# A change to a kernel

A Trainium2 kernel in raw Bass. Each change is traced through the code before it is run; then its result is given, and at the end why.

## The inputs

From the reference program:

~~~python
kernel_name = 'mk_adj_preln_d2_adj_r2_2c888b'
_drawn_inputs = setup_inputs
def setup_inputs(seed: int=0):
    np.random.seed(seed)
    _w = jnp.asarray
    def _rec_inputs():
        import jax
        import jax.numpy as jnp
        _gk = jax.random.key(seed)
        x = -0.001003 + 1 * jax.random.normal(jax.random.fold_in(_gk, 1), (6144, 128), jnp.float32)
        _a = jax.random.bernoulli(jax.random.fold_in(_gk, 2), 0.000325521, (6144, 6144))
        adj = _a.astype(jnp.int32)
        return (x, adj)
    x, adj = _rec_inputs()
    def _L0_gnn_setup():
        import jax, jax.numpy as jnp
        import numpy as np
        M = 6144
        N = 6144
        D = 128
        TEMPERATURE = 0.07
        NEG_PAD = jnp.float32(-2 ** 32 + 1)
        key = jax.random.key(seed)
        k1, k2, k3, k4 = jax.random.split(key, 4)
        xx_anchor = jax.random.normal(k1, (M, D), dtype=jnp.float32)
        inp = jax.random.normal(k2, (N, D), dtype=jnp.float32)
        adj = (jax.random.uniform(k3, (M, N)) < 0.002).astype(jnp.int32)
        limit = jnp.sqrt(6.0 / (D + D)).astype(jnp.float32)
        weight = jax.random.uniform(k4, (D, D), minval=-limit, maxval=limit, dtype=jnp.float32)
        return {'xx_anchor': xx_anchor, 'input': inp, 'adj': adj, 'weight': weight}
    _L0_gnn_all = _L0_gnn_setup()
    _L0_gnn_in = {k: v for k, v in _L0_gnn_all.items() if k in ('input', 'weight')}
    del _L0_gnn_all
    def _L1_gnn_setup():
        import jax, jax.numpy as jnp
        import numpy as np
        N = 4096
        IN = 128
        OUT = 128
        THR = 0.0001
        ALPHA = 0.2
        NEG = -1000000000.0
        key = jax.random.key(seed)
        k1, k2, k3, k4 = jax.random.split(key, 4)
        inp = jax.random.normal(k1, (N, IN), jnp.float32)
        W = jax.random.normal(k2, (IN, OUT), jnp.float32) * (1.414 * np.sqrt(2.0 / (IN + OUT)))
        a = jax.random.normal(k3, (2 * OUT, 1), jnp.float32) * (1.414 * np.sqrt(2.0 / (2 * OUT + 1)))
        adj = jax.random.randint(k4, (N, N), 0, 2, jnp.int32)
        return {'input': inp, 'W': W, 'a': a, 'adj': adj, 'M': N}
    _L1_gnn_all = _L1_gnn_setup()
    _L1_gnn_in = {k: v for k, v in _L1_gnn_all.items() if k in ('W', 'a')}
    del _L1_gnn_all
    return {'x': x, 'adj': adj, 'L0_gnn_input': _L0_gnn_in['input'], 'L0_gnn_weight': _L0_gnn_in['weight'], 'L1_gnn_W': _L1_gnn_in['W'], 'L1_gnn_a': _L1_gnn_in['a']}
def setup_inputs(seed=0):
    import zlib
    import numpy as np
    out = dict(_drawn_inputs(seed))
    spreads = {}
    factors = {}
    for name, (base, spread) in spreads.items():
        noise = np.random.default_rng([zlib.crc32(name.encode()), seed]).standard_normal(out[name].shape)
        drawn = base * np.exp(spread * noise) if base else spread * noise
        out[name] = jnp.asarray(drawn.astype(out[name].dtype))
    for name, factor in factors.items():
        out[name] = (out[name] * factor).astype(out[name].dtype)
    return out
~~~

## The kernel

This version passes the check below. Parts that the changes do not touch are left out, as marked.

~~~python
import concourse.bass as bass
from concourse import mybir
import itertools
from contextlib import ExitStack
F32 = mybir.dt.float32
BF16 = mybir.dt.bfloat16
I32 = mybir.dt.int32
U32 = mybir.dt.uint32
U8 = mybir.dt.uint8
F8 = mybir.dt.float8e4
ALU = mybir.AluOpType
ACT = mybir.ActivationFunctionType
# ... lines 13 to 44 left out
def dense_path(nc, x, adj, inp, w0, w1, a, out):
    N, D = x.shape
    T = N // P
    C = 512
    NC = N // C
    Q = C // P
# ... lines 51 to 54 left out
    with ExitStack() as ctx:
# ... lines 56 to 159 left out
        def attention(layer):
# ... lines 161 to 170 left out
            with nc.Block() as block:
# ... lines 172 to 267 left out
                def _(pe):
                    def mix(c):
                        for q in range(Q):
                            k = c * Q + q
# ... lines 272 to 275 left out
                    with pe.Fori(0, T) as t:
# ... lines 277 to 292 left out
                        for c in range(NC):
                            if c >= 2:
                                pe.wait_ge(turned_kept, t * NC + (c - 1))
                            for q in range(Q):
                                k = c * Q + q
# ... lines 298 to 358 left out
def fast_path(nc, x, adj, inp, w0, w1, a, out, overflow):
    N, D = x.shape
    T = N // P
    B = 4
    SIZES = [B] * (T // B)
    PART = 16
    NB = len(SIZES)
    FROM = [sum(SIZES[:b]) for b in range(NB)]
    FOLD = 512
    BLOCKS = N // FOLD
    G = 3
# ... lines 370 to 379 left out
    FEW = 4
# ... lines 381 to 388 left out
    Q = 8
    NQ = T // Q
    QG = Q * G
# ... lines 392 to 395 left out
    def rows_of(tensor, b, start=0):
        t0, size = FROM[b] - start, SIZES[b]
        return tensor[t0 * P:(t0 + size) * P, :].rearrange("(p j) d -> p j d", j=size)
    def table_of(b):
        g = FROM[b] * P // THIRD
        return rows_of(tables[g], b, g * THIRD // P)
    def last_of(g):
        return max(b for b in range(NB) if FROM[b] * P < (g + 1) * THIRD)
    ctx = ExitStack()
    with ctx:
# ... lines 406 to 423 left out
        idx_near = sb("idx_near", [P, T, G], U32)
# ... lines 425 to 524 left out
        signed, folded, keys_used = sem("signed"), sem("folded"), sem("keys_used")
# ... lines 526 to 543 left out
        def tiles(b):
            return bass.ds(FROM[b], SIZES[b])
        def edges(b):
            return bass.ds(FROM[b] * G, SIZES[b] * G)
# ... lines 548 to 567 left out
        sel = [b[:, 0:QG * RW].rearrange("p (t g c s) -> p t g c s", t=Q, g=G, c=PIECES) for b in (
# ... lines 569 to 572 left out
        sc2, vm2, ex2 = (cand_w[:, i * Q * SLOTS:(i + 1) * Q * SLOTS].rearrange("p (t s) -> p t s", s=SLOTS)
                         for i in range(3))
        pk, pk_w = (above_w[:, i * Q * 3:(i + 1) * Q * 3].rearrange("p (t k) -> p t k", k=3) for i in range(2))
        pk3 = above_w[:, 48:48 + Q * PK // 2].bitcast(BF16).rearrange("p (t k) -> p t k", k=PK)
# ... lines 577 to 579 left out
        nval, sm2 = code_f[:, 80:80 + Q], code_f[:, 96:96 + Q]
        RPARTS = [sum((SIZES[k] * G + 3) // 4 for k in range(b)) for b in range(NB + 1)]
# ... lines 582 to 586 left out
        def halves(j):
            return [b for b in range(NB) if FROM[b] // B == j]
        def rows4(j):
            return bass.ds(j * B, B)
        def rows8(i):
            return bass.ds(i * Q, Q)
        def edges8(i):
            return bass.ds(i * QG, QG)
        with nc.Block() as block:
            @block.sync
            def _(sp):
# ... lines 598 to 600 left out
                for n in range(NB):
                    for u in range(SIZES[n]):
                        for third in range(G):
                            load = (FROM[n] + u) * G + third
# ... lines 605 to 626 left out
                def own(j):
                    for b in halves(j):
                        at = FROM[b] - j * B
# ... lines 630 to 637 left out
                    for b in halves(j):
                        sp.dma_start(rows_of(out, b), x_all[:, tiles(b), :]).then_inc(out_stored, 16)
                sp.wait_ge(out_stored, 16 * NB)
            @block.gpsimd
            def _(pool):
                link = Chain(pool, pool_chain)
                pool.memset(half_c[:], -0.5)
                pool.memset(bits[:], 0.0)
                pool.memset(key_one[:], 0.0)
                link(pool.memset(key_add[:], 0.0))
                for b in range(BLOCKS):
                    last = pool.affine_select(out=bits[:, b, :], in_=bits[:, b, :], compare_op=ALU.not_equal,
                                       fill=float(FOLD // 2 << b), base=0, pattern=[[-1, P]], channel_multiplier=1)
                link(last)
                link(pool.memset(key_one[0:1, :], 1.0))
                link(pool.memset(key_one[32:33, :], 1.0))
                link(pool.memset(key_add[0:1, :], float(FOLD // 2 << BLOCKS)))
                pool.iota(key_add[32:33, :], pattern=[[1, FOLD]], base=-(FOLD // 2), channel_multiplier=0,
                          allow_small_or_imprecise_dtypes=True).then_inc(key_const, 1)
                pool.wait_ge(key_const, 1)
                pool.memset(ident[:], 0.0)
                pool.memset(tri_lt[:], 1.0)
                pool.memset(tri_le[:], 1.0)
                pool.memset(ones[:], 1.0)
                pool.memset(a_sb[:, 2:3], 1.0)
                pool.memset(cum[:, G, :], 0.0)
                pool.memset(hs[:], 0.0)
                pool.memset(step_of[:], 0.0)
                link(pool.memset(zero_c[:], 0.0))
                pool.affine_select(out=ident[:], in_=ident[:], compare_op=ALU.not_equal, fill=1.0, base=0,
                                   pattern=[[-1, P]], channel_multiplier=1)
                link(pool.affine_select(out=step_of[:], in_=step_of[:], compare_op=ALU.not_equal, fill=1.0, base=0,
                                        pattern=[[-1, P]], channel_multiplier=1))
                pool.affine_select(out=step_of[:], in_=step_of[:], compare_op=ALU.not_equal, fill=-1.0, base=1,
                                   pattern=[[-1, P]], channel_multiplier=1)
                pool.affine_select(out=tri_lt[:], in_=tri_lt[:], compare_op=ALU.is_gt, fill=0.0, base=0,
                                   pattern=[[1, P]], channel_multiplier=-1)
                pool.affine_select(out=tri_le[:], in_=tri_le[:], compare_op=ALU.is_ge, fill=0.0, base=0,
                                   pattern=[[1, P]], channel_multiplier=-1)
                pool.iota(iota_b[:], pattern=[[1, P]], base=0, channel_multiplier=0,
                          allow_small_or_imprecise_dtypes=True)
                pool.iota(spare_row[:], pattern=[[1, B], [THIRD, G]], base=1, channel_multiplier=15,
                          allow_small_or_imprecise_dtypes=True)
                pool.iota(slot_of[:], pattern=[[0, BG], [-1, SLOTS]], base=0, channel_multiplier=1,
                          allow_small_or_imprecise_dtypes=True).then_inc(pool_const, 1)
                pool.wait_ge(pool_const, 1)
                link.reset()
                def neighbours(b, first, last):
                    pool.wait_ge(idx_r, b + 1)
                    if b < NB - 1:
                        wait(pool, att_r, b - 1)
                    for e in range(first, last):
                        at = FROM[b] * G + e
                        pool.indirect_dma_start(
                            out=x_of(b)[:, e, :], out_offset=None, in_=inp,
                            in_offset=bass.IndirectOffsetOnAxis(ap=idx_all[:, at:at + 1], axis=0)
                        ).then_inc(X_r[b], 16)
                def scale_mean(b):
                    if b == 0:
                        pool.wait_ge(mean_kept, 1)
                    pool.wait_ge(empty_r, b + 1)
                    size = SIZES[b]
                    link(pool.tensor_tensor(mean_w[:, 0:size], mean_b[:].unsqueeze(1).broadcast_to([P, size, D]),
                                            empty_all[:, tiles(b)].unsqueeze(2).broadcast_to([P, size, D]), ALU.mult))
                def add_mean(b):
                    pool.wait_ge(hx_r, b + 1)
                    pool.tensor_tensor(x_all[:, tiles(b), :], x_all[:, tiles(b), :], mean_w[:, 0:SIZES[b]], ALU.add
                                       ).then_inc(mean_added, 1)
                    pool.wait_ge(mean_added, b + 1)
                def pause():
                    for _ in range(2):
                        link(pool.memset(mean_w[:], 0.0))
                def records(g, first, last):
                    for t in range(first, last):
                        pool.indirect_dma_start(
                            out=E[g][:, t, :], out_offset=None, in_=tables[g],
                            in_offset=bass.IndirectOffsetOnAxis(ap=idx_near[:, t, g:g + 1], axis=0)
                        ).then_inc(E_r[g][t // Q], 16)
                        if t % FEW == FEW - 1:
                            pause()
# ... lines 718 to 724 stand in the diff
                        scale_mean(n - 2)
                        add_mean(n - 2)
                    neighbours(n - 1, BG // 2, BG)
# ... lines 728 to 754 stand in the diff
                act.wait_ge(key_const, 1)
                def convert(n, c):
                    load = FROM[n] * G + c
                    act.wait_ge(adj_loaded[load % RING], (load // RING + 1) * 16)
                    wait(act, folded, load - RING + 1)
                    nc.scalar.activation(sign[:, load % RING, :], ring[:, load % RING, :], ACT.Sign, bias=half_c[:],
                                         scale=1.0).then_inc(signed, 1)
                def hidden_x(b):
                    act.wait_ge(ln_x_r, (FROM[b] + SIZES[b] - 1) // PART + 1)
                    wait(act, hx_turned, b)
                    for t in range(SIZES[b]):
                        tile = FROM[b] + t
                        last = nc.scalar.activation(hx[:, t, :], x_all[:, tile, :], ACT.Relu,
                                                    bias=shift_x[:, tile:tile + 1], scale=rstd_x[:, tile:tile + 1])
                    last.then_inc(hx_r, 1)
                def keep_turned_x(b):
                    act.wait_ge(hx_turned, b + 1)
                    wait(act, g_made, b)
                    nc.scalar.copy(hx_t[:, 0:SIZES[b]], cols(W0, b)).then_inc(hx_kept, 1)
                def keep_high(b):
                    act.wait_ge(g_made, b + 1)
                    wait(act, spread_r, FROM[b])
                    nc.scalar.copy(g3[:, 0, 0:SIZES[b]], cols(W0, b)).then_inc(g_high, 1)
                def keep_R(b):
                    for i in range(0, SIZES[b] * G, 4):
                        width = min(4, SIZES[b] * G - i)
                        act.wait_ge(R_made, RPARTS[b] + i // 4 + 1)
                        nc.scalar.copy(R_all[:, bass.ds(FROM[b] * G + i, width), :],
                                       one_hot_bank(i // 4)[:, 0:width * P].rearrange("p (e r) -> p e r", r=P),
                                       saturate=False).then_inc(R_r, 1)
                def keep_RT(b):
                    for i in range(0, SIZES[b] * G, 4):
                        width = min(4, SIZES[b] * G - i)
                        act.wait_ge(RT_made, RPARTS[b] + i // 4 + 1)
                        nc.scalar.copy(RT_all[:, bass.ds(FROM[b] * G + i, width), :],
                                       one_hot_bank(parts_of(b) + i // 4)[:, 0:width * P].rearrange("p (e r) -> p e r", r=P),
                                       saturate=False).then_inc(RT_r, 1)
                def keep_h(b):
                    act.wait_ge(h_r, b + 1)
                    wait(act, table_stored[b % 2], 16 * (b // 2))
                    nc.scalar.copy(hs[:, b % 2, 0:SIZES[b], 0:D], cols(W1, b)).then_inc(h_kept, 1)
                def exponent(b):
                    act.wait_ge(centred, b + 1)
                    nc.scalar.activation(ex[:, 0:SIZES[b]], sc[:, 0:SIZES[b]], ACT.Exp, bias=zero_c[:],
                                         scale=1.0 / TEMPERATURE).then_inc(ex_r, 1)
                def exponent_of_edges(b):
                    act.wait_ge(d_r, b + 1)
                    nc.scalar.activation(x_e[:, 0:SIZES[b] * G], d_e[:, 0:SIZES[b] * G], ACT.Exp, bias=zero_c[:],
                                         scale=1.0 / TEMPERATURE).then_inc(exp_e_r, 1)
                def hidden(b):
                    act.wait_ge(ln_r, b + 1)
                    wait(act, hid_turned, b)
                    for t in range(SIZES[b]):
                        last = nc.scalar.activation(hid[:, t, :], x_all[:, FROM[b] + t, :], ACT.Relu,
                                                    bias=shift[:, t:t + 1], scale=rstd[:, t:t + 1])
                    last.then_inc(hid_r, 1)
                def keep_turned(b):
                    act.wait_ge(hid_turned, b + 1)
                    wait(act, h_r, b)
                    nc.scalar.copy(hid_t[:, 0:SIZES[b]], cols(W1, b)).then_inc(hid_kept, 1)
                for n in range(NB + 5):
                    b1, b2, b3, b4 = n - 1, n - 2, n - 3, n - 4
                    loads = iter(range(SIZES[n] * G if n < NB else 0))
                    def more(count):
                        for c in itertools.islice(loads, count):
                            convert(n, c)
                    if 0 <= b3 < NB:
                        exponent(b3)
                    more(1)
                    if 0 <= b4 < NB:
                        hidden(b4)
                    more(2)
                    if 0 <= b3 < NB:
                        exponent_of_edges(b3)
                    if 0 <= b4 < NB:
                        keep_turned(b4)
                    more(1)
                    if 0 <= b1 < NB:
                        hidden_x(b1)
                    if 0 <= b4 < NB:
# ... lines 835 to 874 left out
            def _(dve):
# ... lines 876 to 884 left out
                def find(b, u):
                    tile = FROM[b] + u
                    dve.wait_ge(folded, G * (tile + 1))
# ... lines 888 to 891 left out
                def decode(b):
                    q, size = b % 2, SIZES[b]
                    w = size * NKEY
                    dve.wait_ge(keys_used, FROM[b] + size)
# ... lines 896 to 977 left out
                def score(b):
                    n_e = SIZES[b] * G
                    dve.wait_ge(X_r[b], n_e * 16)
                    for t in range(SIZES[b]):
                        dve.wait_ge(spread_r, FROM[b] + t + 1)
# ... lines 983 to 986 left out
                def pieces_of_scores(b):
                    n_e = SIZES[b] * G
                    s, parts = s_e[:, b % 2, 0:n_e], s3[:, 0:n_e]
                    dve.wait_ge(spread_used, FROM[b] + SIZES[b])
# ... lines 991 to 1052 left out
                def add_attention(b):
# ... lines 1054 to 1056 left out
                    for t in range(SIZES[b]):
                        last = nc.vector.bn_stats(stats[:, t, :], x_all[:, FROM[b] + t, :])
# ... lines 1059 to 1130 left out
                def take(i):
                    for g in range(G):
                        dve.wait_ge(E_r[g][i], Q * 16)
                        pieces = E[g][:, rows8(i), D:D + 2].bitcast(BF16)[:, :, 0:PIECES]
                        last = tt(sel[i % 2][:, :, g], ohs_all[:, edges8(i), :].rearrange("p (t g) s -> p t g s", g=G)[:, :, g, :]
                                  .unsqueeze(2).broadcast_to([P, Q, PIECES, SLOTS]),
                                  pieces.unsqueeze(3).broadcast_to([P, Q, PIECES, SLOTS]), ALU.mult)
                    last.then_inc(take_r, 1)
                    dve.wait_ge(take_r, i + 1)
                def centre2(i):
                    dve.wait_ge(rows2_r, i + 1)
                    link(nc.vector.reduce_sum(sc2, S2[i % 2][:, 0:Q * RW].rearrange("p (t c s) -> p t s c", t=Q, c=PIECES), AX))
                    link(tt(sc2, sc2, src_all[:, rows8(i)].unsqueeze(2).broadcast_to([P, Q, SLOTS]), ALU.add))
# ... lines 1144 to 1148 left out
                    tt(sc2, sc2, pk[:, :, 1:2].broadcast_to([P, Q, SLOTS]), ALU.subtract).then_inc(cen2, 1)
# ... lines 1150 to 1183 left out
                def add_own(j):
                    dve.wait_ge(att2_r, j + 1)
                    dve.wait_ge(h2_r[j % 2], 16 * sum(len(halves(k)) for k in range(j % 2, j + 1, 2)))
# ... lines 1187 to 1217 left out
            def _(pe):
                mm, tr = nc.tensor.matmul, nc.tensor.transpose
                pe.wait_ge(key_const, 1)
                def fold(n, c):
                    tile, third = FROM[n] + c // G, c % G
# ... lines 1223 to 1232 left out
                    last.then_inc(folded, 1)
                def spread(b, t):
# ... lines 1235 to 1237 left out
                    wait(pe, spread_used, FROM[b] + t // 3)
                    for g in range(G):
                        for c in range(PIECES):
                            last = mm(spread_bank(t)[:, g * P:(g + 1) * P], R_all[:, (FROM[b] + t) * G + g, :],
# ... lines 1242 to 1251 left out
                def make_R(b):
                    pe.wait_ge(below_r, b + 1)
                    wait(pe, spread_used, FROM[b])
# ... lines 1255 to 1272 left out
                def edges_lists(b):
                    pe.wait_ge(R_r, RPARTS[b + 1])
                    pe.wait_ge(lists3_r, b + 1)
                    for t in range(SIZES[b]):
                        for g in range(G):
                            e = t * G + g
                            last = mm(SA[:, e * LW:(e + 1) * LW], R_all[:, FROM[b] * G + e, :],
                                      lists3[:, b % 2, t, g, 0:LW], start=True, stop=True)
                    last.then_inc(lists_r, 1)
                def rows(b):
                    pe.wait_ge(so_r, b + 1)
                    pe.wait_ge(RT_r, RPARTS[b + 1])
                    for t in range(SIZES[b]):
                        for g in range(G):
                            e = t * G + g
                            last = mm(SB[:, t * RW:(t + 1) * RW], RT_all[:, FROM[b] * G + e, :],
                                      pick3[:, e].rearrange("p c s -> p (c s)"), start=(g == 0), stop=(g == G - 1))
                    last.then_inc(rows_r, 1)
                def edge_shares(b):
                    pe.wait_ge(p_r, b + 1)
                    for t in range(SIZES[b]):
                        for g in range(G):
                            e = t * G + g
                            at = B * RW + e * 2 * PIECES
                            last = mm(SB[:, at:at + 2 * PIECES], R_all[:, FROM[b] * G + e, :],
# ... lines 1298 to 1309 left out
                def turn_hx(b):
                    pe.wait_ge(hx_r, b + 1)
                    wait(pe, g3_r, b)
                    wait(pe, spread_used, FROM[b])
# ... lines 1314 to 1388 left out
                def rows2(i):
                    pe.wait_ge(take_r, i + 1)
                    wait(pe, cen2, i - 1)
                    for t in range(Q):
                        for g in range(G):
                            last = mm(S2[i % 2][:, t * RW:(t + 1) * RW], RT_all[:, (i * Q + t) * G + g, :],
                                      sel[i % 2][:, t, g].rearrange("p c s -> p (c s)"), start=(g == 0), stop=(g == G - 1))
                    last.then_inc(rows2_r, 1)
                def edge_shares2(i):
                    pe.wait_ge(pk_r, i + 1)
                    for t in range(Q):
# ... lines 1400 to 1443 left out
~~~

## The check

Each version is built for the chip and then run in the instruction-level simulator with its race detector on. The run must end, and the outputs must be finite and agree with the reference within bounds. A version can fail by a data race, a semaphore race, a deadlock, NaN or inf, wrong values, a read of memory that it has not written, or a refusal by the build. The simulator fills memory that was never written with NaN and refuses most reads of bytes that still belong to an earlier tile.

## Change 1, to the kernel above

~~~diff
--- before.py
+++ after.py
@@ -718,7 +718,8 @@
                 def third_stored(g):
                     for q in range(2):
                         pool.wait_ge(table_stored[q], 16 * len(range(q, last_of(g) + 1, 2)))
-                EARLY = 8
+                EARLY = 7
+                EARLY_GROUPS = [3, 3, 3, 2]
                 for n in range(1, NB):
                     neighbours(n - 1, 0, BG // 2)
                     if n >= 2:
@@ -728,27 +729,28 @@
                     if n == EARLY:
                         pool.wait_ge(inp_summed, 1)
                         third_stored(0)
-                    if n >= EARLY:
-                        for k in range(3):
-                            first = 12 * (n - EARLY) + 4 * k
-                            if first + 4 <= FROM[n]:
-                                pool.wait_ge(folded, min((FROM[n] + SIZES[n]) * G + 2 * k + 2, T * G))
-                                records(0, first, first + 4)
-                pool.wait_ge(folded, T * G)
+                    if EARLY <= n < EARLY + len(EARLY_GROUPS):
+                        for k in range(EARLY_GROUPS[n - EARLY]):
+                            first = FEW * (sum(EARLY_GROUPS[:n - EARLY]) + k)
+                            pool.wait_ge(folded, (FROM[n] + SIZES[n]) * G + 2 * k + 2)
+                            records(0, first, first + FEW)
                 scale_mean(NB - 2)
                 add_mean(NB - 2)
                 third_stored(1)
-                records(1, 0, 2 * Q)
+                pool.wait_ge(folded, T * G)
+                records(1, 0, 3 * FEW)
                 neighbours(NB - 1, 0, BG // 2)
                 scale_mean(NB - 1)
                 add_mean(NB - 1)
                 neighbours(NB - 1, BG // 2, BG)
-                records(1, 2 * Q, 5 * Q)
+                records(1, 3 * FEW, 4 * Q)
                 records(0, FROM[NB - 1], T)
                 third_stored(2)
                 records(2, 0, 2 * Q)
+                records(1, 4 * Q, 5 * Q)
+                records(2, 2 * Q, 4 * Q)
                 records(1, 5 * Q, T)
-                records(2, 2 * Q, T)
+                records(2, 4 * Q, T)
             @block.scalar
             def _(act):
                 link = Chain(act, act_chain)
~~~

### Trace

1. The diff, hunk by hunk.
   - `EARLY` goes from 8 to 7, and `EARLY_GROUPS = [3, 3, 3, 2]` is new. This moves the pool waits on `inp_summed` and `table_stored` to n=7.
   - The early `records(0, ...)` loop gets new trips. It touches `idx_near`, `E[0]`, `tables[0]`, `E_r[0]`, `folded` and `mean_w` (through `pause`).
   - The wait `folded >= T * G` moves below `scale_mean`/`add_mean(NB - 2)` and `third_stored(1)`.
   - The `E[1]` gathers are cut at 12, 32, 40 and 48 instead of 16, 40 and 48.
   - The `E[2]` gathers are cut at 16, 32 and 48, interleaved with `E[1]`.

2. Constants. N=6144 and P=128 give T=48. B=4 gives NB=12 and FROM[b]=4b. G=3, Q=8, NQ=6, FEW=4 and T*G=144. THIRD is defined in omitted lines; three tables over N rows with `idx_near[..., g]` suggest 2048. Then `last_of` is 3, 7 and 11.

3. Coverage of `E[0]`. The new first is `FEW * (sum(EARLY_GROUPS[:n - EARLY]) + k)`.
   - n=7: 0, 4, 8.
   - n=8: 12, 16, 20.
   - n=9: 24, 28, 32.
   - n=10: 36, 40.
   - Tiles 0..43 are therefore gathered early, and `records(0, FROM[NB - 1], T)` adds 44..47. Each `E_r[0][i]` gets 8 increments of 16, which is 128, matching `dve.wait_ge(E_r[g][i], Q * 16)`. No tile is missed or doubled.

4. Coverage of `E[1]` and `E[2]`. `E[1]` is 0..12, 12..32, 32..40, 40..48. `E[2]` is 0..16, 16..32, 32..48. Both are complete, with 128 per `E_r` semaphore. The cut at 12 falls inside group 1, but `take(1)` waits for all 128, so a partial group is never consumed.

5. The `folded` targets with the `min` gone. n=7: 98, 100, 102. n=8: 110, 112, 114. n=9: 122, 124, 126. n=10: 134, 136. The largest is 136, below 144, so none is unreachable by count. The old n=8, 9 and 10 trips used the same formula, with `neighbours(n - 1, ...)` already issued.

6. Can n=7 deadlock on `folded >= 102`? Those are loads 96..101, the first six of block 8. At that point pool has issued `neighbours(6)` and `add_mean(5)`. The old n=8 trip waited for 114, the first six of block 9, with `neighbours(7)` and `add_mean(6)` issued. Every block number is shifted by one, so the dependence of ACT step n+1 on pool work has the same shape. Its visible parts, `exponent(b3)`, `hidden(b4)`, `exponent_of_edges(b3)`, `keep_turned(b4)` and `hidden_x(b1)`, are all relative to n. No new cycle appears in the printed lines.

7. Can n=7 deadlock in `third_stored(0)`? It needs `table_stored[0] >= 32` and `table_stored[1] >= 32`, so blocks 0..3 must be stored. Block 3 is b4 of ACT step 7. Its later stages use gathers of block 3, and the step's newest gather can be that of block 6, already issued. The kernel reaches `third_stored(1)` with `neighbours(10)` issued and block 7 needed, the same gap of three blocks. Two things differ: `add_mean(10)` has also been issued there, and in the old order all adjacency folds are done. At n=7, `mean_added` is 6, beyond block 3. The sync engine's table stores sit in omitted lines 605 to 626, so their position against the loads cannot be fully checked. Nothing printed requires pool's n=8 work first.

8. `inp_summed` at n=7. `scale_mean(0)` at n=2 already waited for `mean_kept`. A mean of the input would follow its sum, although the incrementing lines are omitted. The wait is retained before the first `E[0]` write, so any guard it gives over storage is kept.

9. Do the `E[1]` writes still follow the last fold? The sequence is now `third_stored(1)`, `pool.wait_ge(folded, T * G)`, `records(1, 0, 3 * FEW)`. The wait is still ahead of the first `E[1]` write. What moved above it is `scale_mean(10)`, `add_mean(10)` and a wait. `scale_mean` waits on `empty_r` and `add_mean` on `hx_r >= 11`, so their operands have their own guards. Closed by the wait line.

10. `mean_w` is cleared by `pause` and used by `scale_mean` and `add_mean`. At n=7 the pauses come after `add_mean(5)`, which ends with `pool.wait_ge(mean_added, b + 1)`. Each memset goes through `link`, and `scale_mean(6)` writes afterwards. Near the tail, `pause` never falls between `scale_mean` and `add_mean`. The Trainium skill's GPSIMD reference warns that consecutive Pool instructions are no barrier between cores; the waits and links cover this use.

11. Are the `idx_near` columns ready? Pool trip n waits `idx_r >= n` inside `neighbours(n - 1, ...)`, covering blocks up to n-1. The old test `first + 4 <= FROM[n]` kept the gather inside that range. New n=7 ends at 12 <= 28, n=8 at 24 <= 32, n=9 at 36 <= 36. At n=10 the group 36..39 is block 9 and is covered, but 40..43 is block 10, while only `idx_r >= 10` has been waited for. The old bound is exceeded here.

12. Does `folded >= 136` supply the missing order? It covers loads 0..135, so it includes load 135, the fourth of block 11. On ACT that load is converted by the second `more(1)` of step 11, after `exponent(8)` waited for `centred >= 9` and `exponent_of_edges(8)` waited for `d_r >= 9`. Both are semaphores that follow vector work on block 8. ACT is strict FIFO, so convert 135 cannot precede those waits. If the vector loop places block 8's centring in its step 11, after `decode(10)` in step 10, the write of `idx_near` comes first in the vector queue and the order is transitive. The vector loop and the exact `idx_near` write are omitted, so printed lines do not establish this. ACT's stagger of three blocks makes it the natural arrangement, but the closure is conditional.

13. Moving `E[1]` 32..40 behind `third_stored(2)` only delays it. `E[2]` still starts after `third_stored(2)`, so all twelve table stores have landed by then. `take(0)` needs `E[2]` 0..8, issued before the delayed parts. Between the tail gathers behind `third_stored(2)` the code waits only in `pause`, for Pool's own memsets, so the reorder cannot stall itself. Operands and shapes are unchanged.

14. Weighing. Counts, coverage and guards for `E`, `tables` and `mean_w` hold. The riskiest new access is the gather reading `idx_near` for tiles 40..43 at n=10. It is protected only by `pool.wait_ge(folded, (FROM[n] + SIZES[n]) * G + 2 * k + 2)` at 136, through the ACT waits on block 8 ahead of load 135. If that chain does not reach `decode(10)`, a data race would be met first. A stall in `third_stored(0)` ranks below it. The forecast leans to a pass, with the race as the main alternative.

Verdict before the run: it passes the check (chance of passing: 64 in 100).

### Result

The version read memory that it had not written, or went out of bounds.

~~~text
RuntimeError: Attempt to read data for sbuf tensor idx_near (id: 14) accessed memory that's uninitialized
~~~

## Trying a fix

Step 11 found it: the uninitialized `idx_near` of the message is likely its columns for tiles 40..43, read at n=10 with only `idx_r >= 10` waited for. Step 12's hoped-for cover by `folded >= 136` fails. A repair must supply `idx_r >= 11` before that group.

~~~diff
--- before.py
+++ after.py
@@ -734,4 +734,5 @@
                             first = FEW * (sum(EARLY_GROUPS[:n - EARLY]) + k)
                             pool.wait_ge(folded, (FROM[n] + SIZES[n]) * G + 2 * k + 2)
+                            pool.wait_ge(idx_r, first // B + 1)
                             records(0, first, first + FEW)
                 scale_mean(NB - 2)
~~~

Each early group now waits for the index block it reads; only the last wait is new, `idx_r >= 11`. It cannot add a deadlock: `neighbours(10, 0, BG // 2)` makes the same wait next, with only gathers and pauses between. The main risk is that left-out vector lines raise `idx_r` before `idx_near` is written, though the old bound `first + 4 <= FROM[n]` suggests otherwise. A pass is likely; a hidden second fault remains possible. Chance of passing: 80 in 100.

The patched version passed the check.

The run bears out the missing order: the wait before each group cures the fault on the check; the patched version was not run on a chip. It does not show where the vector engine writes `idx_near` or raises `idx_r`, lines the tries guessed at. All early groups stay in their trips. No valid overlap is given up: tiles 40..43 now wait until block 10's indices are signalled, which their gathers need. The other ten groups' waits repeat counts already passed.

## Why change 1 failed

A gather for block b needs `idx_r >= b + 1`. The rule comes from `neighbours`, which opens with `pool.wait_ge(idx_r, b + 1)`. Its gathers read `idx_all`; that the same count covers `idx_near` rests on left-out vector lines, and the pass of the patched version agrees with it. Before the change, `if first + 4 <= FROM[n]` kept the early gathers inside it: `first` = 40 was reached only at n=11, where 44 <= 44.

A chip could be harmed too: the Trainium skill's DMA page leaves ordering to semaphore waits, and unwritten offsets would fetch wrong rows or bad addresses (not run).

The trace in hindsight. Step 11 reached the place: "40..43 is block 10, while only `idx_r >= 10` has been waited for". Step 12 then went wrong by hoping for an order through ACT: "If the vector loop places block 8's centring in its step 11, after `decode(10)` in step 10". Its count of load 135 and of the ACT waits is right, but `centred >= 9` and `d_r >= 9` concern block 8, and the arrangement of the vector loop was assumed. The printed code already showed the kernel's own guard, `idx_r`, and the deleted bound. A dropped guard with no printed replacement should have outweighed a conjectured chain.

Step 14 named a data race as the alternative; the checker met the same missing order as an uninitialised read. The stall feared in steps 7 and 14 did not appear in the patched version, which keeps `EARLY = 7` and `third_stored(0)` there.

To carry over. When a hand-written schedule replaces a computed bound on early gathers, compute the highest tile of each trip and compare its block with the last index semaphore value that the issuing queue has waited for. A wait on another counter stands in for it only where the code shows that the index write is ordered before that count.
